# A change to a kernel

A Trainium2 kernel in raw Bass. Each change is traced through the code before it is run; then its result is given, and at the end why.

## The inputs

From the reference program:

~~~python
kernel_name = 'mk_macaron_d1_jaxref_r8_663ae5'
_drawn_inputs = setup_inputs
def setup_inputs(seed: int=0):
    np.random.seed(seed)
    _w = jnp.asarray
    def _L0_attn_setup():
        import jax, jax.numpy as jnp
        import numpy as np
        import math
        DIM_EMB = 128
        DIM_QK = 128
        DIM_V = 128
        NORM_FACT = 1.0 / math.sqrt(DIM_EMB)
        key = jax.random.key(seed)
        k0, k1, k2, k3 = jax.random.split(key, 4)
        x = jax.random.normal(k0, (4, 512, DIM_EMB), dtype=jnp.float32)
        s = 1.0 / math.sqrt(DIM_EMB)
        Wq = jax.random.uniform(k1, (DIM_QK, DIM_EMB), jnp.float32, -s, s)
        Wk = jax.random.uniform(k2, (DIM_QK, DIM_EMB), jnp.float32, -s, s)
        Wv = jax.random.uniform(k3, (DIM_V, DIM_EMB), jnp.float32, -s, s)
        return {'x': x, 'Wq': Wq, 'Wk': Wk, 'Wv': Wv}
    _L0_attn_in = _L0_attn_setup()
    def _L0_ffn_setup():
        import jax, jax.numpy as jnp
        import numpy as np
        TOP_K = 8
        key = jax.random.key(seed)
        ks = jax.random.split(key, 6)
        B, S, D, F, E = (2, 128, 128, 64, 64)
        x = jax.random.normal(ks[0], (B, S, D), dtype=jnp.float32)
        centroids = jax.random.normal(ks[1], (E, D), dtype=jnp.float32) * 0.05
        expert_biases = jnp.zeros((E,), dtype=jnp.float32)
        Ws_up = jax.random.normal(ks[2], (D, F), dtype=jnp.float32) / np.sqrt(D)
        Ws_down = jax.random.normal(ks[3], (F, D), dtype=jnp.float32) / np.sqrt(F)
        W_up = jax.random.normal(ks[4], (E, D, F), dtype=jnp.float32) / np.sqrt(D)
        W_down = jax.random.normal(ks[5], (E, F, D), dtype=jnp.float32) / np.sqrt(F)
        return {'x': x, 'centroids': centroids, 'expert_biases': expert_biases, 'Ws_up': Ws_up, 'Ws_down': Ws_down, 'W_up': W_up, 'W_down': W_down}
    _L0_ffn_in = _L0_ffn_setup()
    _d = {'L0_attn_x': _L0_attn_in['x'], 'L0_attn_Wq': _L0_attn_in['Wq'], 'L0_attn_Wk': _L0_attn_in['Wk'], 'L0_attn_Wv': _L0_attn_in['Wv'], 'L0_ffn_centroids': _L0_ffn_in['centroids'], 'L0_ffn_expert_biases': _L0_ffn_in['expert_biases'], 'L0_ffn_Ws_up': _L0_ffn_in['Ws_up'], 'L0_ffn_Ws_down': _L0_ffn_in['Ws_down'], 'L0_ffn_W_up': _L0_ffn_in['W_up'], 'L0_ffn_W_down': _L0_ffn_in['W_down']}
    _x0 = _d['L0_attn_x']
    _d['L0_attn_x'] = jax.random.normal(jax.random.fold_in(jax.random.key(seed), 1), (1, 2048, 128), dtype=_x0.dtype)
    del _x0
    return _d
def setup_inputs(seed=0):
    import zlib
    import numpy as np
    out = dict(_drawn_inputs(seed))
    spreads = {'L0_ffn_expert_biases': (0.0, 0.1)}
    factors = {}
    for name, (base, spread) in spreads.items():
        noise = np.random.default_rng([zlib.crc32(name.encode()), seed]).standard_normal(out[name].shape)
        drawn = base * np.exp(spread * noise) if base else spread * noise
        out[name] = jnp.asarray(drawn.astype(out[name].dtype))
    for name, factor in factors.items():
        out[name] = (out[name] * factor).astype(out[name].dtype)
    return out
~~~

## The kernel

This version passes the check below. Parts that the changes do not touch are left out, as marked.

~~~python
from contextlib import ExitStack
import concourse.bass as bass
from concourse import mybir
F32 = mybir.dt.float32
F32R = mybir.dt.float32r
ALU = mybir.AluOpType
ACT = mybir.ActivationFunctionType
AX = mybir.AxisListType.X
P = 128
CH = 512
TPC = CH // P
EPS = 1e-5
TOP = 8
# ... lines 14 to 19 stand in the diff
TINY = 1e-15
def macaron_kernel(nc, x_d, wup_d, wdn_d, wsup_d, wsdn_d, cent_d, bias_d, wq_d, wk_d, wv_d, out_d):
    T, D = x_d.shape
    E = cent_d.shape[1]
    F = wsup_d.shape[1]
    assert D == P and 2 * F == P and 2 * E == P and T % CH == 0
    NT = T // P
    NCH = T // CH
    PAIRS = E // 2
    UNITS = PAIRS + 1
    NQ = NT // GT
    GW = GT * P
    KB = T // CH
    NORM = 1.0 / float(D) ** 0.5
    NR = 4
    WP = 8
    PW = E * F // WP
    SP = 4
    x_v = x_d.rearrange("(t p) d -> p t d", p=P)
    out_v = out_d.rearrange("(t p) d -> p t d", p=P)
    with ExitStack() as ctx:
        def sb(name, shape, dt=F32, stack=ctx):
            return stack.enter_context(nc.sbuf_tensor(name, shape, dt))
        def sem(name):
            return ctx.enter_context(nc.semaphore(name))
        x = sb("x", [P, NT, D])
        ident = sb("ident", [P, P])
        spread = sb("spread", [P, E], F32R)
        wup = [sb("wup_hi", [P, E * F], F32R), sb("wup_lo", [P, E * F], F32R)]
        wdn = [sb("wdn_hi", [P, PAIRS, D], F32R), sb("wdn_lo", [P, PAIRS, D], F32R)]
        early = ctx.enter_context(ExitStack())
        xnT_b = [sb("xnT_hi_b", [P, 2, CH], F32R, early)]
        xn_b, cwT_b1 = sb("xn_b", [P, TPC, D], F32, early), sb("cwT_b1", [P, CH], F32R, early)
        xnT_b.append(sb("xnT_lo_b", [P, 2, CH], F32R, early))
        biased_b, aff_b = sb("biased_b", [P, TPC, E], F32, early), sb("aff_b", [P, TPC, E], F32, early)
        early.close()
        qT = [sb("qT_hi", [P, T], F32R), sb("qT_lo", [P, T], F32R)]
        kT = [sb("kT_hi", [P, T], F32R), sb("kT_lo", [P, T], F32R)]
        v = [sb("v_hi", [P, NT, D], F32R), sb("v_lo", [P, NT, D], F32R)]
        SM = E + F + 3 * D
        small = [sb("small_hi", [P, SM], F32R), sb("small_lo", [P, SM], F32R)]
        wsdn = [sb("wsdn_hi", [F, D], F32R), sb("wsdn_lo", [F, D], F32R)]
        bias = sb("bias", [P, E])
        mhalf = sb("mhalf", [P, TPC])
        cen = [s[:, 0:E] for s in small]
        wsup = [s[:, E:E + F] for s in small]
        wq, wk, wv = ([s[:, E + F + i * D:E + F + (i + 1) * D] for s in small] for i in range(3))
        cwT_0 = sb("cwT_0", [P, CH], F32R)
        stat = sb("stat", [P, 2, TPC, 6])
        mv = sb("mv", [P, 2, TPC, 2])
        rs = sb("rs", [P, 2, 4, TPC])
        rec = sb("rec", [P, TPC, E])
        sil = sb("sil", [P, TPC, E])
        rest = sb("rest", [P, TPC, E])
        top = sb("top", [P, TPC, TOP])
        wsum = sb("wsum", [P, 2, TPC])
        cw2 = sb("cw2", [P, TPC, 2 * E])
        ffn = ctx.enter_context(ExitStack())
        sel = sb("sel", [P, E, F], F32R, ffn)
        xnT_a = [sb("xnT_hi_a", [P, 2, CH], F32R, ffn), sb("xnT_lo_a", [P, 2, CH], F32R, ffn)]
        xn_a, cwT_a1 = sb("xn_a", [P, TPC, D], F32, ffn), sb("cwT_a1", [P, CH], F32R, ffn)
        biased_a, aff_a = sb("biased_a", [P, TPC, E], F32, ffn), sb("aff_a", [P, TPC, E], F32, ffn)
        silu = sb("silu", [P, NS, CH], F32, ffn)
        gated = sb("gated", [P, NG, CH], F32, ffn)
        with ExitStack() as first:
            raws = sb("raws", [P, SM], F32, first)
            rawd = sb("rawd", [F, D], F32, first)
        gpart = [sb("gpart_hi", [P, NGP, CH], F32R, ffn), sb("gpart_lo", [P, NGP, CH], F32R, ffn)]
        with ExitStack() as first:
            raw = sb("raw", [P, NR, PW], F32, first)
        x2T = [sb("x2T_hi", [P, CH], F32R, ffn), sb("x2T_lo", [P, CH], F32R, ffn)]
        yT = sb("yT", [P, CH], F32, ffn)
        xn2 = sb("xn2", [P, TPC, D], F32, ffn)
        ffn.close()
        xnT, xn, cwT = [xnT_a, xnT_b], [xn_a, xn_b], [[cwT_0, cwT_a1], [cwT_0, cwT_b1]]
        biased, aff = [biased_a, biased_b], [aff_a, aff_b]
        pT = [sb("pT_hi", [P, 2, NT, GW], F32R), sb("pT_lo", [P, 2, NT, GW], F32R)]
        prow = sb("prow", [P, T])
        pmax = sb("pmax", [P, KB])
        nmax = sb("nmax", [P, 2])
        psums = sb("psums", [P, NT, KB])
        pinv = sb("pinv", [P, 2, GT, 2])
        oT = sb("oT", [P, GW])
        bank = [ctx.enter_context(nc.psum_tensor(f"bank{i}", [P, CH], F32)) for i in range(4)]
        lrow = ctx.enter_context(nc.psum_tensor("lrow", [P, 4 * CH], F32))
        hid = [lrow[:, 0:CH], lrow[:, CH:2 * CH]]
        gate = [lrow[:, 2 * CH:3 * CH], lrow[:, 3 * CH:4 * CH]]
        yacc = [bank[0], bank[1]]
        mp, mq = bank[2], bank[3]
        tb, ob = [bank[2], bank[3]], [bank[0], bank[1]]
        s_x = [sem(f"x_in{c}") for c in range(NCH)]
        s_small, s_bias = sem("small_in"), sem("bias_in")
        s_raw = [sem(f"raw_in{i}") for i in range(NR)]
# ... lines 113 to 123 left out
        s_dve = sem("dve_step")
        p_st, p_rs, p_xn, p_xT, p_hi, p_lo = (sem("p_" + n) for n in ("stats", "rstd", "xn", "xT", "hi", "lo"))
        p_aff, p_affs, p_bias, p_max, p_sil, p_top, p_w, p_inv, p_cw, p_cwT, p_cwr = (
            sem("p_" + n) for n in ("aff", "aff_read", "biased", "max", "sil", "top", "w", "inv", "cw", "cwT", "cwT_read"))
        e_y, e_yT, e_x, e_st, e_rs, e_xn, e_xT, e_hi, e_lo = (
            sem("e_" + n) for n in ("y", "yT", "x", "stats", "rstd", "xn", "xT", "hi", "lo"))
        e_pr, e_prhi, e_prlo = sem("e_proj"), sem("e_proj_hi"), sem("e_proj_lo")
# ... lines 131 to 137 stand in the diff
            units = [u for u in range(UNITS) if on_pool(u) == pool]
            return U // UNITS * len(units) + sum(u <= U % UNITS for u in units)
        def wait_low(eng, U):
            pool = on_pool(U % UNITS)
            eng.wait_ge(s_glop if pool else s_glo, lows(U, pool))
        def flat(t):
            return t[:, :, :].rearrange("p t d -> p (t d)")
        def low_part(eng, U):
            m = P if U % UNITS else F
            eng.wait_ge(s_ghi, U + 1)
            return eng.tensor_tensor(gpart[1][0:m, U % NGP, :], gated[0:m, U % NG, :],
                                     gpart[0][0:m, U % NGP, :].bitcast(F32), ALU.subtract)
        def piece(k, part):
            w = (wup[part], flat(wdn[part]))[k % 2]
            return w[:, (k // 2) * PW:(k // 2 + 1) * PW]
# ... lines 153 to 169 stand in the diff
                sp.wait_ge(e_x, NCH + c + 1)
                sp.dma_start(out_v[:, c * TPC:(c + 1) * TPC, :], x[:, c * TPC:(c + 1) * TPC, :]).then_inc(s_out, 16)
            sp.wait_ge(s_out, 16 * NCH)
        @block.gpsimd
        def _(pool):
            steps = [0]
            def link(ins):
                steps[0] += 1
                ins.then_inc(s_pool, 1)
                pool.wait_ge(s_pool, steps[0])
            def rstd(k, n, stats, done):
                pool.wait_ge(stats, n + 1)
                ve, y, t, r = (rs[:, k, i, :] for i in range(4))
                link(nc.gpsimd.tensor_scalar(ve, mv[:, k, :, 1], EPS, None, ALU.add))
                link(nc.gpsimd.tensor_tensor(y, ve, mhalf[:, :], ALU.pow))
                link(nc.gpsimd.tensor_tensor(t, y, y, ALU.mult))
                link(nc.gpsimd.tensor_tensor(t, t, ve, ALU.mult))
                link(nc.gpsimd.tensor_scalar(t, t, -0.5, 1.5, ALU.mult, ALU.add))
                nc.gpsimd.tensor_tensor(r, y, t, ALU.mult).then_inc(done, 1)
            def piece_lo(k):
                pool.wait_ge(s_whi, k + 1)
                nc.gpsimd.tensor_tensor(piece(k, 1), raw[:, k % NR, :], piece(k, 0).bitcast(F32), ALU.subtract).then_inc(s_w, 1)
            def weights(n):
                pool.wait_ge(p_sil, n + 1)
                pool.wait_ge(p_top, n + 1)
                link(nc.gpsimd.tensor_tensor(rec[:, :, :], rec[:, :, :], sil[:, :, :], ALU.mult))
                nc.gpsimd.tensor_tensor(rec[:, :, :], rec[:, :, :], rest[:, :, :], ALU.mult).then_inc(p_w, 1)
            def normed_weights(n):
                pool.wait_ge(p_inv, n + 1)
                inv = wsum[:, 1, :].unsqueeze(2).to_broadcast([P, TPC, E])
                link(nc.gpsimd.tensor_tensor(cw2[:, :, 0:E].bitcast(F32R), rec[:, :, :], inv, ALU.mult))
                link(nc.gpsimd.tensor_tensor(rec[:, :, :], rec[:, :, :], inv, ALU.mult))
                nc.gpsimd.tensor_tensor(cw2[:, :, E:2 * E], rec[:, :, :], cw2[:, :, 0:E], ALU.subtract).then_inc(p_cw, 1)
            link(nc.gpsimd.memset(ident[:, :], 0.0))
            nc.gpsimd.affine_select(out=ident[:, :], in_=ident[:, :], compare_op=ALU.not_equal, fill=1.0,
                                    base=0, pattern=[[-1, P]], channel_multiplier=1).then_inc(s_id, 1)
            link(nc.gpsimd.memset(mhalf[:, :], -0.5))
            for f in range(2):
                for c in range(NCH):
                    n = f * NCH + c
# ... lines 210 to 224 stand in the diff
                            if u == 22:
                                weights(n + 1)
                            if u == 25:
                                normed_weights(n + 1)
                        if f == 0 and c and u == 14:
                            rstd(1, c - 1, e_st, e_rs)
# ... lines 231 to 233 left out
        def _(act):
            def silu_unit(u, n):
                U = n * UNITS + u
                m = P if u else F
                act.wait_ge(s_hid, U + 1)
                if U >= NS:
                    act.wait_ge(s_gated, U - NS + 1)
                nc.scalar.activation(silu[0:m, U % NS, :], hid[U % 2][0:m, :], ACT.Silu).then_inc(s_silu, 1)
            def hi_unit(u, n):
                U = n * UNITS + u
                m = P if u else F
# ... lines 245 to 247 left out
                nc.scalar.copy(gpart[0][0:m, U % NGP, :], gated[0:m, U % NG, :]).then_inc(s_ghi, 1)
            def pro_hi(n):
                act.wait_ge(p_xT, n + 1)
                nc.scalar.copy(xnT[n // NCH][0][:, n % 2, :], mp[:, :]).then_inc(p_hi, 1)
            def pro_sil(n):
                act.wait_ge(p_affs, n + 1)
                nc.scalar.activation(sil[:, :, :], aff[n // NCH][:, :, :], ACT.Silu).then_inc(p_sil, 1)
            def pro_cwT(n):
                act.wait_ge(p_cwT, n + 1)
                nc.scalar.copy(cwT[n // NCH][n % 2][:, :], mp[:, :]).then_inc(p_cwr, 1)
            def epi_y(n):
                act.wait_ge(s_down, (n + 1) * UNITS)
                if n:
                    act.wait_ge(e_yT, n)
                nc.scalar.mul(yT[:, :], yacc[n % 2][:, :], 0.5).then_inc(e_y, 1)
            def epi_hi(c):
                act.wait_ge(e_xT, c + 1)
# ... lines 265 to 273 stand in the diff
            def make_sel(k):
                at = slice(k * E // SP, (k + 1) * E // SP)
                nc.scalar.copy(sel[:, at, :], spread[:, at].bitcast(F32).unsqueeze(2)
                               .to_broadcast([P, E // SP, F])).then_inc(s_sel, 1)
            act.wait_ge(s_small, 16 * 6)
# ... lines 279 to 300 stand in the diff
                            if u == 12:
                                pro_hi(n + 1)
                            if u == 18:
                                pro_sil(n + 1)
                            if u == 31:
                                pro_cwT(n + 1)
                        if c:
                            if u == 5:
# ... lines 309 to 320 stand in the diff
                if f == 0:
                    def exp_bank(t, j):
                        if j == 0:
                            act.wait_ge(a_mx, t + 1)
                        if t:
                            act.wait_ge(a_t, KB * (t - 1) + j + 1)
                        nc.scalar.activation(prow[:, j * CH:(j + 1) * CH], lrow[:, j * CH:(j + 1) * CH], ACT.Exp,
                                             bias=nmax[:, t % 2:t % 2 + 1], accum_out=psums[:, t, j:j + 1]).then_inc(a_exp, 1)
                    def turn_hi(t, q):
# ... lines 330 to 332 left out
                        nc.scalar.copy(pT[0][:, t // GT % 2, 4 * q:4 * q + 4, t % GT * P:(t % GT + 1) * P],
                                       tb[q % 2][:, :].rearrange("p (k n) -> p k n", n=P)).then_inc(a_thi, 1)
                    def o_copy(g):
# ... lines 336 to 338 left out
                        nc.scalar.copy(oT[:, :], ob[g % 2][:, 0:GW]).then_inc(a_oc, 1)
# ... lines 340 to 354 left out
                    for k in range(SP):
                        make_sel(k)
# ... lines 357 to 359 left out
        def _(dve):
            steps = [0]
            def link(ins):
                steps[0] += 1
                ins.then_inc(s_dve, 1)
                dve.wait_ge(s_dve, steps[0])
            def gate_unit(u, n):
                U = n * UNITS + u
# ... lines 368 to 371 left out
                if u == 0:
                    nc.vector.tensor_copy(gated[0:F, U % NG, :], silu[0:F, U % NS, :]).then_inc(s_gated, 1)
# ... lines 374 to 376 left out
                nc.vector.tensor_tensor(gated[:, U % NG, :], silu[:, U % NS, :], gate[R % 2], ALU.mult).then_inc(s_gated, 1)
            def lo_unit(u, n):
                if not on_pool(u):
                    low_part(nc.vector, n * UNITS + u).then_inc(s_glo, 1)
            def raw_stats(k, c, tiles):
                for i in tiles:
                    ins = nc.vector.bn_stats(stat[:, k, i, :], x[:, c * TPC + i, :])
                return ins
            def stats(k, c, done, tiles=range(TPC)):
                link(raw_stats(k, c, tiles))
                for i in range(TPC):
                    ins = nc.vector.bn_aggr(mv[:, k, i, :], stat[:, k, i, :])
                ins.then_inc(done, 1)
            def normed(k, n, c, dst, ready, done, tiles=range(TPC)):
                dve.wait_ge(ready, n + 1)
                for i in tiles:
                    ins = nc.vector.tensor_scalar(dst[:, i, :], x[:, c * TPC + i, :], mv[:, k, i, 0:1],
                                                  rs[:, k, 3, i:i + 1], ALU.subtract, ALU.mult)
                if TPC - 1 in tiles:
                    ins.then_inc(done, 1)
            def pro_lo(n):
                dve.wait_ge(p_hi, n + 1)
                hi, lo = (a[:, n % 2, :] for a in xnT[n // NCH])
                nc.vector.tensor_tensor(lo, mp[:, :], hi.bitcast(F32), ALU.subtract).then_inc(p_lo, 1)
            def bc(ap):
                return ap.unsqueeze(1).to_broadcast([P, TPC, E])
            def pro_aff(n, step):
                f = n // NCH
# ... lines 405 to 415 stand in the diff
                if step == 0:
                    dve.wait_ge(p_bias, n + 1)
                    for i in range(TPC):
                        ins = nc.vector.max(top[:, i, :], b[:, i, :])
                    ins.then_inc(p_max, 1)
                if step == 1:
                    dve.wait_ge(p_max, n + 1)
                    for i in range(TPC):
                        ins = nc.vector.match_replace(rest[:, i, :], top[:, i, :], b[:, i, :], LOWEST)
                    link(ins)
# ... lines 426 to 431 stand in the diff
                link(nc.vector.tensor_scalar(wsum[:, 0, :], wsum[:, 0, :], 1e-8, None, ALU.add))
                nc.vector.reciprocal(wsum[:, 1, :], wsum[:, 0, :]).then_inc(p_inv, 1)
            def epi_x(n, c):
                dve.wait_ge(e_yT, n + 1)
                nc.vector.tensor_tensor(x[:, c * TPC:(c + 1) * TPC, :], x[:, c * TPC:(c + 1) * TPC, :],
                                        mq[:, :].rearrange("p (t d) -> p t d", d=D), ALU.add).then_inc(e_x, 1)
            def epi_lo(c):
                dve.wait_ge(e_hi, c + 1)
# ... lines 440 to 451 stand in the diff
            nc.vector.tensor_tensor(spread[:, :], ident[:, 0:E], ident[:, E:2 * E], ALU.add).then_inc(s_spread, 1)
            dve.wait_ge(s_wh, 2)
            nc.vector.tensor_tensor(small[1][:, :], raws[:, :], small[0][:, :].bitcast(F32), ALU.subtract).then_inc(s_wl, 1)
            nc.vector.tensor_tensor(wsdn[1][:, :], rawd[:, :], wsdn[0][:, :].bitcast(F32), ALU.subtract).then_inc(s_wl, 1)
            dve.wait_ge(s_bias, 16)
            for f in range(2):
                for c in range(NCH):
                    n = f * NCH + c
                    if c == 0:
                        if f == 0:
                            normed(0, n, 0, xn[f], p_rs, p_xn)
# ... lines 463 to 471 stand in the diff
                            lo_unit(*((u - 1, n) if u else (UNITS - 1, n - 1)))
                        if c + 1 < NCH:
                            if u == 0:
                                if f == 0:
                                    dve.wait_ge(s_x[c + 1], 16)
                                raw_stats(0, c + 1, (0, 1))
# ... lines 478 to 489 left out
                            if u == 18:
                                pro_top(n + 1, 0)
                            if u == 20:
                                pro_top(n + 1, 1)
                            if u == 22:
                                pro_top(n + 1, 2)
                            if u == 24:
                                pro_sum(n + 1)
                        if c:
                            if u == 9:
                                epi_x(n - 1, c - 1)
                            if f == 0:
                                if u == 10:
                                    epi_stats(c - 1)
                                if u == 16:
                                    normed(1, c - 1, c - 1, xn2, e_rs, e_xn, (0, 1))
                                if u == 17:
# ... lines 507 to 536 stand in the diff
                        link(nc.vector.tensor_scalar(pinv[:, g % 2, :, 0], pinv[:, g % 2, :, 1], NORM, None, ALU.mult))
                    def add_o(g):
                        dve.wait_ge(a_oT, g + 1)
                        inverse(g)
                        for i in range(GT):
                            ins = nc.vector.scalar_tensor_tensor(
                                out=x[:, GT * g + i, :], in0=ob[g % 2][:, GW + i * P:GW + (i + 1) * P],
                                scalar=pinv[:, g % 2, i, 0:1], in1=x[:, GT * g + i, :], op0=ALU.mult, op1=ALU.add)
                        ins.then_inc(a_x, 1)
                    for t in range(NT):
                        if t == T_XT:
                            normed(0, NCH, 0, xn[1], p_rs, p_xn)
# ... lines 549 to 557 stand in the diff
                            stats(0, 0, p_st)
                        if t == T_XT:
                            pro_lo(NCH)
                        if t == T_AFF:
                            pro_aff(NCH, 0)
                            pro_aff(NCH, 1)
                            pro_top(NCH, 0)
                    pro_top(NCH, 1)
                    pro_top(NCH, 2)
                    for j in range(KB):
                        turn_lo(NT - 1, j)
                    pro_sum(NCH)
# ... lines 570 to 573 left out
        def _(pe):
            def product(out, a, b):
                nc.tensor.matmul(out, a[0], b[1], start=True, stop=False)
                nc.tensor.matmul(out, a[1], b[0], start=False, stop=False)
                return nc.tensor.matmul(out, a[0], b[0], start=False, stop=True)
            def up(u, n):
                U = n * UNITS + u
                if n == 0 and u and (u - 1) % (PAIRS // WP) == 0:
                    pe.wait_ge(s_w, 2 * ((u - 1) // (PAIRS // WP)) + 1)
                if U >= 2:
# ... lines 584 to 589 stand in the diff
                        pe.wait_ge(s_gated, n * UNITS + u - 1 if u > 2 else n * UNITS + u - 2)
                    if n % NCH == 0 and (u - 1) % (PAIRS // SP) == 0:
                        pe.wait_ge(s_sel, n // NCH * SP + (u - 1) // (PAIRS // SP) + 1)
                    one = sel[:, 2 * u - 2:2 * u, :].rearrange("p e f -> p (e f)")
                    nc.tensor.matmul(gate[R % 2], one, cwT[n // NCH][n % 2][:, :], start=True, stop=True).then_inc(s_gate, 1)
            def down(u, n):
                U = n * UNITS + u
                m = P if u else F
                if n == 0 and u and (u - 1) % (PAIRS // WP) == 0:
                    pe.wait_ge(s_w, 2 * ((u - 1) // (PAIRS // WP)) + 2)
# ... lines 600 to 607 left out
                nc.tensor.matmul(y, w[0], g[0], start=False, stop=(u == UNITS - 1)).then_inc(s_down, 1)
            def turn(src, ps, done):
                for i in range(TPC):
                    ins = nc.tensor.transpose(ps[:, i * P:(i + 1) * P], src[:, i * P:(i + 1) * P], ident[:, :])
                ins.then_inc(done, 1)
            def pro_xT(n):
# ... lines 614 to 616 left out
                turn(flat(xn[n // NCH]), mp, p_xT)
            def pro_aff(n):
                pe.wait_ge(p_lo, n + 1)
                for i in range(TPC):
                    ins = product(mp[:, i * E:(i + 1) * E], [a[:, n % 2, i * P:(i + 1) * P] for a in xnT[n // NCH]], cen)
                ins.then_inc(p_aff, 1)
            def pro_cw(n):
                pe.wait_ge(p_cw, n + 1)
                turn(flat(cw2), mp, p_cwT)
# ... lines 626 to 632 stand in the diff
            def epi_xT(c):
                pe.wait_ge(e_xn, c + 1)
                turn(flat(xn2), mq, e_xT)
# ... lines 636 to 650 stand in the diff
                    n = f * NCH + c
                    if n == 0:
# ... lines 653 to 662 stand in the diff
                            down(UNITS - LAG + u, n - 1)
                        if c + 1 < NCH:
                            if u == 11:
                                pro_xT(n + 1)
                            if u == 14:
                                pro_aff(n + 1)
                            if u == 30:
                                pro_cw(n + 1)
                        if c:
                            if u == 8:
                                epi_yT(n - 1)
# ... lines 674 to 695 stand in the diff
                            pe.wait_ge(a_tlo, 4 * t + q - 1)
                        if q == 0 and t == T_XT:
                            pe.wait_ge(p_lo, NCH + 1)
                        if q == 0 and t == T_AFF:
                            pe.wait_ge(p_bias, NCH + 1)
                        turn(prow[:, q * CH:(q + 1) * CH], tb[q % 2], a_t)
                    def weigh(g, ks):
                        for k in ks:
# ... lines 704 to 711 left out
                            ins = nc.tensor.matmul(o, v[0][:, k, :], p[0], start=False, stop=(k == NT - 1))
                            if k == NT - 1:
                                ins.then_inc(a_o, 1)
                    def turn_o(g):
                        pe.wait_ge(a_oc, g + 1)
                        for i in range(GT):
                            ins = nc.tensor.transpose(ob[g % 2][:, GW + i * P:GW + (i + 1) * P],
                                                      oT[:, i * P:(i + 1) * P], ident[:, :])
                        ins.then_inc(a_oT, 1)
                    pe.wait_ge(e_prlo, 3 * NCH)
                    half = NT // GT
                    for t in range(NT):
                        g = t // GT
                        at = t % GT * half
# ... lines 726 to 732 stand in the diff
                                if t == T_XT:
                                    pe.wait_ge(a_tlo, 4 * (t - 1) + 3)
                                    pro_xT(NCH)
                                if t == T_AFF:
                                    pe.wait_ge(a_tlo, 4 * (t - 1) + 3)
                                    pro_aff(NCH)
# ... lines 739 to 741 left out
                    for j in range(KB):
# ... lines 743 to 747 left out
def kernel(L0_attn_x, L0_attn_Wq, L0_attn_Wk, L0_attn_Wv, L0_ffn_centroids, L0_ffn_expert_biases,
# ... lines 749 to 756 left out
    arrays = {
# ... lines 758 to 764 left out
        "wq": np.asarray(L0_attn_Wq).T,
        "wk": np.asarray(L0_attn_Wk).T,
# ... lines 767 to 775 left out
~~~

## The check

Each version is built for the chip and then run in the instruction-level simulator with its race detector on. The run must end, and the outputs must be finite and agree with the reference within bounds. A version can fail by a data race, a semaphore race, a deadlock, NaN or inf, wrong values, a read of memory that it has not written, or a refusal by the build. The simulator fills memory that was never written with NaN and refuses most reads of bytes that still belong to an earlier tile.

## Change 1, to the kernel above

~~~diff
--- before.py
+++ after.py
@@ -14,6 +14,8 @@
 LAG = 3
 NS, NG, NGP = 3, 3, 4
 GT = 2
+PRE = 8
+LEAD = 3
 T_XT, T_AFF = 13, 14
 SHARE = (0, 1, 1, 6)
 LOWEST = -3.4e38
@@ -131,7 +133,12 @@
         a_l, a_mx, a_exp, a_t, a_thi, a_tlo = (sem("a_" + n) for n in ("logits", "max", "exp", "pT", "pT_hi", "pT_lo"))
         a_o, a_oc, a_oT, a_x = (sem("a_" + n) for n in ("o", "o_copied", "oT", "x"))
         def proj_bank(c, k):
-            return lrow[:, k * CH:(k + 1) * CH] if c == NCH - 1 else mq[:, :]
+            if c == NCH - 1:
+                return (lrow[:, (KB - 1) * CH:KB * CH], bank[0][:, :], bank[1][:, :])[k]
+            return (mq, bank[0], mp)[k][:, :] if c == NCH - 2 else mq[:, :]
+        def proj_parts(c, k):
+            return [(kT[h][:, c * CH:(c + 1) * CH], qT[h][:, c * CH:(c + 1) * CH],
+                     v[h][:, c * TPC:(c + 1) * TPC, :].rearrange("p t d -> p (t d)"))[k] for h in range(2)]
         def on_pool(u):
             return u % 2 == 1
         def lows(U, pool):
@@ -153,17 +160,19 @@
         block = ctx.enter_context(nc.Block())
         @block.sync
         def _(sp):
-            for c in range(NCH):
+            def load_x(c):
                 sp.dma_start(x[:, c * TPC:(c + 1) * TPC, :], x_v[:, c * TPC:(c + 1) * TPC, :]).then_inc(s_x[c], 16)
-                if c == 0:
-                    for src, lo, n in ((cent_d, 0, E), (wsup_d, E, F), (wq_d, E + F, D),
-                                       (wk_d, E + F + D, D), (wv_d, E + F + 2 * D, D)):
-                        sp.dma_start(raws[:, lo:lo + n], src).then_inc(s_small, 16)
-                    sp.dma_start(rawd[:, :], wsdn_d).then_inc(s_small, 16)
-                    sp.dma_start(bias[:, :], bias_d.partition_broadcast(P)).then_inc(s_bias, 16)
+            load_x(0)
+            for src, lo, n in ((cent_d, 0, E), (wsup_d, E, F), (wq_d, E + F, D),
+                               (wk_d, E + F + D, D), (wv_d, E + F + 2 * D, D)):
+                sp.dma_start(raws[:, lo:lo + n], src).then_inc(s_small, 16)
+            sp.dma_start(rawd[:, :], wsdn_d).then_inc(s_small, 16)
+            sp.dma_start(bias[:, :], bias_d.partition_broadcast(P)).then_inc(s_bias, 16)
             for k in range(2 * WP):
                 if k >= NR:
                     sp.wait_ge(s_w, k - NR + 1)
+                if NR <= k < NR + NCH - 1:
+                    load_x(k - NR + 1)
                 src = (wup_d, wdn_d)[k % 2][:, (k // 2) * PW:(k // 2 + 1) * PW]
                 sp.dma_start(raw[:, k % NR, :], src).then_inc(s_raw[k % NR], 16)
             for c in range(NCH):
@@ -210,15 +219,16 @@
                     if c == 0:
                         rstd(0, n, p_st, p_rs)
                         if f == 0:
-                            for k in range(NR):
+                            for k in range(PRE):
                                 piece_lo(k)
-                        weights(n)
-                        normed_weights(n)
+                        else:
+                            weights(n)
+                            normed_weights(n)
                     for u in range(UNITS):
                         if on_pool(u):
                             low_part(nc.gpsimd, n * UNITS + u).then_inc(s_glop, 1)
-                        if n == 0 and u % 2 == 0 and NR + u // 2 < 2 * WP:
-                            piece_lo(NR + u // 2)
+                        if n == 0 and u % 2 == 0 and PRE + u // 2 < 2 * WP:
+                            piece_lo(PRE + u // 2)
                         if c + 1 < NCH:
                             if u == 4:
                                 rstd(0, n + 1, p_st, p_rs)
@@ -265,9 +275,7 @@
                 nc.scalar.copy(x2T[0][:, :], mq[:, :]).then_inc(e_hi, 1)
             def epi_proj_hi(c, k):
                 act.wait_ge(e_pr, 3 * c + k + 1)
-                dst = (qT[0][:, c * CH:(c + 1) * CH], kT[0][:, c * CH:(c + 1) * CH],
-                       v[0][:, c * TPC:(c + 1) * TPC, :].rearrange("p t d -> p (t d)"))[k]
-                nc.scalar.copy(dst, proj_bank(c, k)).then_inc(e_prhi, 1)
+                nc.scalar.copy(proj_parts(c, k)[0], proj_bank(c, k)).then_inc(e_prhi, 1)
             def piece_hi(k):
                 act.wait_ge(s_raw[k % NR], 16 * (k // NR + 1))
                 nc.scalar.copy(piece(k, 0), raw[:, k % NR, :]).then_inc(s_whi, 1)
@@ -279,22 +287,29 @@
             nc.scalar.copy(small[0][:, :], raws[:, :]).then_inc(s_wh, 1)
             nc.scalar.copy(wsdn[0][:, :], rawd[:, :]).then_inc(s_wh, 1)
             act.wait_ge(s_spread, 1)
-            for k in range(SP):
-                make_sel(k)
-            for k in range(NR):
-                piece_hi(k)
+            make_sel(0)
             for f in range(2):
                 for c in range(NCH):
                     n = f * NCH + c
                     if c == 0:
                         if f == 0:
+                            piece_hi(0)
                             pro_hi(n)
+                            for k in range(1, 6):
+                                piece_hi(k)
                             pro_sil(n)
+                            for k in range(6, PRE):
+                                piece_hi(k)
+                            for u in range(LEAD):
+                                silu_unit(u, n)
+                            for k in range(1, SP):
+                                make_sel(k)
                             pro_cwT(n)
                     for u in range(UNITS):
-                        silu_unit(u, n)
-                        if n == 0 and u % 2 == 0 and NR + u // 2 < 2 * WP:
-                            piece_hi(NR + u // 2)
+                        if n or u >= LEAD:
+                            silu_unit(u, n)
+                        if n == 0 and u % 2 == 0 and PRE + u // 2 < 2 * WP:
+                            piece_hi(PRE + u // 2)
                         if u or c:
                             hi_unit(*((u - 1, n) if u else (UNITS - 1, n - 1)))
                         if c + 1 < NCH:
@@ -309,12 +324,15 @@
                                 epi_y(n - 1)
                             if f == 0 and u == 19:
                                 epi_hi(c - 1)
-                            if f == 0 and u in (23, 26, 29):
+                            if f == 0 and u in (23, 26, 29)[:1 if c == NCH - 1 else 3]:
                                 epi_proj_hi(c - 1, (23, 26, 29).index(u))
                     if c == NCH - 1:
                         hi_unit(UNITS - 1, n)
+                        if f == 0:
+                            epi_proj_hi(c - 1, 1)
                         epi_y(n)
                         if f == 0:
+                            epi_proj_hi(c - 1, 2)
                             epi_hi(c)
                             for k in range(3):
                                 epi_proj_hi(c, k)
@@ -405,11 +423,10 @@
                 ps = mp[:, 0:TPC * E].rearrange("p (t e) -> p t e", e=E)
                 if step == 0:
                     dve.wait_ge(p_aff, n + 1)
-                    link(nc.vector.tensor_copy(rest[:, :, :], ps))
-                    link(nc.vector.tensor_tensor(rec[:, :, :], rest[:, :, :], ps, ALU.mult))
+                    link(nc.vector.tensor_scalar(rec[:, :, :], ps, 0.0, 2 * TINY, ALU.is_ge, ALU.mult))
+                    nc.vector.scalar_tensor_tensor(out=aff[f][:, :, :], in0=ps, scalar=TINY, in1=rec[:, :, :],
+                                                   op0=ALU.subtract, op1=ALU.add).then_inc(p_affs, 1)
                 else:
-                    link(nc.vector.tensor_scalar(rec[:, :, :], rec[:, :, :], TINY * TINY, 2 * TINY, ALU.is_lt, ALU.mult))
-                    nc.vector.tensor_tensor(aff[f][:, :, :], rec[:, :, :], ps, ALU.add).then_inc(p_affs, 1)
                     nc.vector.tensor_tensor(biased[f][:, :, :], ps, bc(bias[:, :]), ALU.add).then_inc(p_bias, 1)
             def pro_top(n, step):
                 b = biased[n // NCH]
@@ -426,6 +443,19 @@
                     nc.vector.tensor_tensor(rest[:, :, :], rest[:, :, :], b[:, :, :], ALU.not_equal)
                 if step == 2:
                     nc.vector.reciprocal(rec[:, :, :], aff[n // NCH][:, :, :]).then_inc(p_top, 1)
+            def first_weights(n):
+                for step in range(3):
+                    pro_top(n, step)
+                dve.wait_ge(p_sil, n + 1)
+                dve.wait_ge(p_top, n + 1)
+                link(nc.vector.tensor_tensor(rec[:, :, :], rec[:, :, :], sil[:, :, :], ALU.mult))
+                nc.vector.tensor_tensor(rec[:, :, :], rec[:, :, :], rest[:, :, :], ALU.mult).then_inc(p_w, 1)
+                pro_sum(n)
+                dve.wait_ge(p_inv, n + 1)
+                inv = wsum[:, 1, :].unsqueeze(2).to_broadcast([P, TPC, E])
+                link(nc.vector.tensor_tensor(cw2[:, :, 0:E].bitcast(F32R), rec[:, :, :], inv, ALU.mult))
+                link(nc.vector.tensor_tensor(rec[:, :, :], rec[:, :, :], inv, ALU.mult))
+                nc.vector.tensor_tensor(cw2[:, :, E:2 * E], rec[:, :, :], cw2[:, :, 0:E], ALU.subtract).then_inc(p_cw, 1)
             def pro_sum(n):
                 dve.wait_ge(p_w, n + 1)
                 link(nc.vector.tensor_reduce(wsum[:, 0, :], rec[:, :, :], AX, ALU.add))
@@ -440,12 +470,18 @@
                 nc.vector.tensor_tensor(x2T[1][:, :], mq[:, :], x2T[0][:, :].bitcast(F32), ALU.subtract).then_inc(e_lo, 1)
             def epi_proj_lo(c, k):
                 dve.wait_ge(e_prhi, 3 * c + k + 1)
-                dst = [(qT[h][:, c * CH:(c + 1) * CH], kT[h][:, c * CH:(c + 1) * CH],
-                        v[h][:, c * TPC:(c + 1) * TPC, :].rearrange("p t d -> p (t d)"))[k] for h in range(2)]
+                dst = proj_parts(c, k)
                 nc.vector.tensor_tensor(dst[1], proj_bank(c, k), dst[0].bitcast(F32), ALU.subtract).then_inc(e_prlo, 1)
             def epi_stats(c):
                 dve.wait_ge(e_x, c + 1)
                 stats(1, c, e_st)
+            def max_bank(t, j):
+                dve.wait_ge(a_l, KB * t + j + 1)
+                return nc.vector.reduce_max(pmax[:, j:j + 1], lrow[:, j * CH:(j + 1) * CH], AX)
+            def row_max(t):
+                if t >= 2:
+                    dve.wait_ge(a_exp, KB * (t - 1))
+                nc.vector.tensor_reduce(nmax[:, t % 2:t % 2 + 1], pmax[:, :], AX, ALU.max, negate=True).then_inc(a_mx, 1)
             dve.wait_ge(s_x[0], 16)
             stats(0, 0, p_st)
             dve.wait_ge(s_id, 1)
@@ -463,9 +499,7 @@
                             pro_lo(n)
                             pro_aff(n, 0)
                             pro_aff(n, 1)
-                            for step in range(3):
-                                pro_top(n, step)
-                            pro_sum(n)
+                            first_weights(n)
                     for u in range(UNITS):
                         gate_unit(u, n)
                         if u or c:
@@ -507,30 +541,31 @@
                                     normed(1, c - 1, c - 1, xn2, e_rs, e_xn, (2, 3))
                                 if u == 19:
                                     epi_lo(c - 1)
-                                if u in (23, 26, 29):
+                                if u in (23, 26, 29)[:1 if c == NCH - 1 else 3]:
                                     epi_proj_lo(c - 1, (23, 26, 29).index(u))
                     if c == NCH - 1:
                         lo_unit(UNITS - 1, n)
+                        if f == 0:
+                            epi_proj_lo(c - 1, 1)
                         epi_x(n, c)
                         if f == 0:
                             epi_stats(c)
+                            for j in range(KB - 1):
+                                max_bank(0, j)
+                            epi_proj_lo(c - 1, 2)
                             normed(1, c, c, xn2, e_rs, e_xn)
                             epi_lo(c)
-                            for k in range(3):
-                                epi_proj_lo(c, k)
+                            epi_proj_lo(c, 0)
+                            epi_proj_lo(c, 1)
+                            link(max_bank(0, KB - 1))
+                            row_max(0)
+                            epi_proj_lo(c, 2)
                 if f == 0:
                     def turn_lo(t, q):
                         dve.wait_ge(a_thi, 4 * t + q + 1)
                         at = (slice(None), t // GT % 2, slice(4 * q, 4 * q + 4), slice(t % GT * P, (t % GT + 1) * P))
                         nc.vector.tensor_tensor(pT[1][at], tb[q % 2][:, :].rearrange("p (k n) -> p k n", n=P),
                                                 pT[0][at].bitcast(F32), ALU.subtract).then_inc(a_tlo, 1)
-                    def max_bank(t, j):
-                        dve.wait_ge(a_l, KB * t + j + 1)
-                        return nc.vector.reduce_max(pmax[:, j:j + 1], lrow[:, j * CH:(j + 1) * CH], AX)
-                    def row_max(t):
-                        if t >= 2:
-                            dve.wait_ge(a_exp, KB * (t - 1))
-                        nc.vector.tensor_reduce(nmax[:, t % 2:t % 2 + 1], pmax[:, :], AX, ALU.max, negate=True).then_inc(a_mx, 1)
                     def inverse(g):
                         link(nc.vector.tensor_reduce(pinv[:, g % 2, :, 0], psums[:, GT * g:GT * (g + 1), :], AX, ALU.add))
                         link(nc.vector.reciprocal(pinv[:, g % 2, :, 1], pinv[:, g % 2, :, 0]))
@@ -549,9 +584,10 @@
                         for j in range(KB):
                             if t:
                                 turn_lo(t - 1, j)
-                            ins = max_bank(t, j)
-                        link(ins)
-                        row_max(t)
+                                ins = max_bank(t, j)
+                        if t:
+                            link(ins)
+                            row_max(t)
                         if t % GT == 1 and t // GT >= 2:
                             add_o(t // GT - 2)
                         if t == T_XT - 1:
@@ -584,6 +620,7 @@
                     pe.wait_ge(s_silu, U - 1)
                 w = [a[:, (u - 1) * P:u * P] for a in wup] if u else wsup
                 product(hid[U % 2][0:P if u else F, :], w, [a[:, n % 2, :] for a in xnT[n // NCH]]).then_inc(s_hid, 1)
+            def spread_gate(u, n):
                 if u:
                     R = n * PAIRS + u - 1
                     if R >= 2:
@@ -626,7 +663,7 @@
             def epi_yT(n):
                 pe.wait_ge(e_y, n + 1)
                 if 0 < n <= NCH:
-                    pe.wait_ge(e_prlo, 3 * n)
+                    pe.wait_ge(e_prlo, 3 * n - 2 if n == NCH - 1 else 3 * n)
                 elif n:
                     pe.wait_ge(e_x, n)
                 turn(yT, mq, e_yT)
@@ -636,15 +673,20 @@
             def epi_proj(c, k):
                 if k == 0:
                     pe.wait_ge(e_lo, c + 1)
-                elif c < NCH - 1:
+                elif c < NCH - 2:
                     pe.wait_ge(e_prlo, 3 * c + k)
                 out = proj_bank(c, k)
                 if k < 2:
-                    ins = product(out, (wq, wk)[k], [a[:, :] for a in x2T])
+                    ins = product(out, (wk, wq)[k], [a[:, :] for a in x2T])
                 else:
                     for i in range(TPC):
                         ins = product(out[:, i * D:(i + 1) * D], [a[:, i * P:(i + 1) * P] for a in x2T], wv)
                 ins.then_inc(e_pr, 1)
+            def logits(t, j):
+                if t:
+                    pe.wait_ge(a_exp, KB * (t - 1) + j + 1)
+                product(lrow[:, j * CH:(j + 1) * CH], [a[:, t * P:(t + 1) * P] for a in qT],
+                        [a[:, j * CH:(j + 1) * CH] for a in kT]).then_inc(a_l, 1)
             pe.wait_ge(s_id, 1)
             for f in range(2):
                 for c in range(NCH):
@@ -653,10 +695,14 @@
                         pro_xT(n)
                         pe.wait_ge(s_wl, 2)
                         pro_aff(n)
+                        for u in range(LEAD):
+                            up(u, n)
                         pro_cw(n)
                     pe.wait_ge(p_cwr, n + 1)
                     for u in range(UNITS):
-                        up(u, n)
+                        if n or u >= LEAD:
+                            up(u, n)
+                        spread_gate(u, n)
                         if u >= LAG:
                             down(u - LAG, n)
                         elif c:
@@ -674,22 +720,27 @@
                             if f == 0:
                                 if u == 18:
                                     epi_xT(c - 1)
-                                if u in (22, 25, 28):
+                                if u in (22, 25, 28)[:1 if c == NCH - 1 else 3]:
                                     epi_proj(c - 1, (22, 25, 28).index(u))
                     if c == NCH - 1:
                         for u in range(UNITS - LAG, UNITS):
                             down(u, n)
+                            if f == 0 and u == UNITS - LAG:
+                                epi_proj(c - 1, 1)
+                        if f == 0:
+                            pe.wait_ge(e_prlo, 3 * c - 2)
+                            logits(0, 0)
+                            logits(0, 1)
                         epi_yT(n)
                         if f == 0:
+                            logits(0, 2)
+                            epi_proj(c - 1, 2)
                             epi_xT(c)
                             for k in range(3):
                                 epi_proj(c, k)
+                            pe.wait_ge(e_prlo, 3 * c + 1)
+                            logits(0, KB - 1)
                 if f == 0:
-                    def logits(t, j):
-                        if t:
-                            pe.wait_ge(a_exp, KB * (t - 1) + j + 1)
-                        product(lrow[:, j * CH:(j + 1) * CH], [a[:, t * P:(t + 1) * P] for a in qT],
-                                [a[:, j * CH:(j + 1) * CH] for a in kT]).then_inc(a_l, 1)
                     def turn_p(t, q):
                         pe.wait_ge(a_exp, KB * t + q + 1)
                         if 4 * t + q >= 2:
@@ -726,7 +777,7 @@
                         for j, n_k in enumerate(SHARE):
                             if t:
                                 turn_p(t - 1, j)
-                            logits(t, j)
+                                logits(t, j)
                             if j == KB - 1:
                                 if t % GT == 1 and g >= 2:
                                     turn_o(g - 2)
~~~

### Trace

1. The hunks, in order.
- Constants PRE=8 and LEAD=3.
- `proj_bank` and `proj_parts`: chunk 2 uses mq, bank0, mp; chunk 3 uses lrow bank 3, bank0, bank1; k=0 becomes K and k=1 becomes Q.
- SP: x chunks 1..3 load at k=4..6.
- Pool: 8 pieces first; `weights`/`normed_weights` only for later n.
- ACT: pieces, sel and three silu units reordered; chunk 2 projection copies for k=1 and k=2 moved past the loop.
- DVE: `pro_aff` arithmetic, `first_weights`, early `max_bank`/`row_max`.
- PE: `up` split from `spread_gate`; `epi_yT` wait of 3n-2 at n=3; early `logits(0, j)`.

2. Sizes: NT=16, NCH=4, KB=4, UNITS=33, PAIRS=32, 16 pieces. No tensor is added, so space is unchanged.

3. Does the start-up deadlock? SP sends pieces 0..3, then at k=4 waits s_w>=1. Pool runs `rstd(0)` (needs DVE's first `stats`), then `piece_lo(0)` on s_whi>=1. ACT reaches `piece_hi(0)` after s_small and s_spread; DVE gives s_spread after stats and s_id. ACT `pro_hi(0)` needs PE's p_xT, which needs Pool's rstd, which comes before any piece. `piece_hi(4)` and `(5)` need s_w>=1 and 2, met by Pool alone. `pro_sil` needs p_affs, from PE's `pro_aff(0)` and DVE, neither waiting on later ACT work. `piece_hi(7)` needs s_w>=4. This part closes.

4. The lead units. PE issues up(0), up(1), up(2) before `pro_cw(0)`. up(1) waits s_w>=1; up(2) rewrites hid[0] on s_silu>=1, which is `silu_unit(0)` after pieces 6 and 7. ACT waits s_hid 1, 2, 3 and fills silu slots 0..2, with no s_gated wait since U<3. Then make_sel 1..3, then `pro_cwT` on PE's `pro_cw`, which needs DVE's p_cw; DVE needs only p_sil and its own counts. In the loop up(3) waits s_silu>=2, before hid[1] is rewritten. `spread_gate` uses R, u and n only, so the split leaves no undefined name. Gate u=9 needs s_sel>=2, already issued. Closed.

5. Remaining pieces: piece 8+j at even u=2j on ACT and Pool, the last (15) at u=14. up(17) needs s_w>=9, up(29) needs 15, down(29) needs 16. All are earlier in u. raw (8 KiB) shares bytes with x2T, yT and xn2; yT is first written by `epi_y(0)` during n=1, long after u=14 of n=0 and after PE consumed every s_w. Closed.

6. x loads: DVE waits `s_x[c + 1]` at u=0. SP issues load_x(1) after s_w>=1, which Pool gives without DVE's loop. Closed.

7. `pro_aff` step 0: rec = (ps>=0)*2·TINY, aff = (ps-TINY)+rec. At ps=0 that is TINY; at ps<0 it is ps-TINY. Never zero, and negligible elsewhere. Each instruction has one PSUM tensor input, within the Trainium skill's PSUM page, which allows VectorE at most one. rec is linked before it is read. Is rec still being read by Pool from the former chunk? DVE waits p_aff(n+1), which PE increments after `pro_cw(n)`, which waited p_cw from Pool's last read of rec. Closed. The dropped copy to rest leaves rest first written in `match_replace`, after the same wait.

8. `first_weights(0)`: rec comes from the reciprocal (p_top waited), sil from ACT (p_sil waited), rest from the `not_equal` ahead of the reciprocal. Does p_top cover rest? The Trainium skill's PSUM page gives VectorE as strict FIFO, but its VectorE page warns that program order alone does not make a read safe. Here the reciprocal's increment follows the write in that queue, and the linked multiply stands between as well. aff is read after the p_bias wait, a later instruction than its write. wsum is linked, then p_inv waited. cw2's high half is written two links before its read. Closed.

9. p_w and p_cw now have two incrementing engines. Could Pool's increment satisfy DVE's wait for 1? Pool's `weights(1)` waits p_top>=2, and `normed_weights(1)` waits p_inv>=2, both from DVE instructions issued after `first_weights(0)`. DVE's own increments are thus first. cw2 and sil rewrites are ordered through p_aff(2) and p_affs(2). Closed.

10. K/Q swap: product uses `(wk, wq)[k]`; `proj_parts` gives kT for 0 and qT for 1. Both hi and lo use the same function. Consistent.

11. Chunk 2 projections. k=0 at u=22 of n=3 goes to mq after e_lo>=3. k=1 after down(30) goes to bank0: yacc[0] belonged to n=2 and PE waited e_y>=3 in `epi_yT(2)`. n=3 accumulates in bank1, so down(31), down(32) are untouched. k=2 goes to mp: the last reader was `pro_cwT(3)`, and PE waited p_cwr>=4. The missing e_prlo wait is therefore covered.

12. Early logits. PE waits e_prlo>=7: 6 from chunks 0 and 1, plus (2,0), so kT chunks 0..2 and qT tile 0 exist. Lrow banks 0 and 1 are hid; 2 is gate[0]. down(32) waits for the low part of unit 131, which follows s_ghi, gated and silu of all units, hence every read of hid and gate. Closed.

13. `epi_yT(3)` writes mq with e_prlo>=7: the sole pending mq user was (2,0). `epi_xT(3)` then waits e_xn>=4, after DVE's `epi_x(3)` read mq. `epi_proj(3,0)` goes to lrow bank 3 after e_lo>=4. (3,1) reuses bank0: DVE's lo(2,1) precedes epi_x(3) and hence e_lo 4; ACT's read precedes that. (3,2) uses bank1, whose `epi_y(3)` reader PE awaited. `logits(0,3)` waits e_prlo>=10; DVE's order (2,1)=8, (2,2)=9, (3,0)=10 makes that exactly kT chunk 3 and bank 3 read. x2T is rewritten by `epi_hi(3)` after e_xT 4, behind (2,2) on PE, where the skill states matmuls complete in program order.

14. Deadlock at the tail? PE: (2,1), down, logits 0 and 1, yT, logits 2, (2,2), xT, (3,0..2), logits 3. ACT: hi, hi(2,1), y, hi(2,2), epi_hi, hi(3,0..2). DVE: lo, lo(2,1), x, stats, max 0..2, lo(2,2), normed, epi_lo, lo(3,0), lo(3,1), max 3, row_max, lo(3,2). Counts: e_pr 8 for hi(2,1); a_l 3 precedes (2,2); e_prhi 9 precedes normed; max 3 needs a_l 4, which needs e_prlo 10 only. The Pool call for e_rs 4 is in lines left out; its e_st partner still comes before the max calls. No cycle appears.

15. Do early pmax and nmax land on live ffn bytes? Offsets from the ffn start: sel 16K, xnT 24K, xn 26K, cwT 28K, biased and aff 30K, silu 36K, gated 42K, gpart 58K, x2T 62K, yT 64K, xn2 66K. pT ends at 64K, prow 72K, and pmax starts at 72K, beyond. prow covers xn2, but exp(0) waits a_mx 1, after logits(0,3), after `epi_xT(3)`. Closed.

16. Attention, t=0: DVE and PE skip what was already done; a_l and a_mx still count 4 and 1. t=1 logits wait a_exp>=j+1. PE waits e_prlo>=12 first, so banks 0..3 are free for tb and ob.

17. Every checked wait covers its access. The riskiest new access is `logits(0, KB - 1)` over the K projection's bank, closed by `pe.wait_ge(e_prlo, 3 * c + 1)`. The forecast is a pass, with the residual risk in the left-out lines.

Verdict before the run: it passes the check (chance of passing: 88 in 100).

### Result

The version passed the check.

## Why change 1 passed

A near version failed with a data race:

~~~text
RaceCondition: Single-core race (core 0)
READ(aff_a) without proper synchronization with prior op WRITE(aff_a) which is DVE instruction #18, but this READ is only synchronized with DVE instructions through #17.
Prior Instruction I-2669 : DVE TensorScalarPtr wait:S[dve_step]>=2 out=[dt.float32@aff_a_set:[[256, 128], [1, 256]]] in=[dt.float32@bank2_set:[[512, 128], [1, 256]], 0.000000000000001, dt.float32@rec_set:[[256, 128], [1, 256]]] op0=AluOpType.subtract reverse0=False op1=AluOpType.add reverse1=False apply_transpose=False is_tensor_scalar_addr=False is_scalar_tensor_tensor=True is_tensor_tensor_scan=False negate_second_output=False  update:S[p_aff_read]++1
[cut]
~~~

From that version to this one:

~~~diff
--- before.py
+++ after.py
@@ -445,7 +445,6 @@
                     nc.vector.reciprocal(rec[:, :, :], aff[n // NCH][:, :, :]).then_inc(p_top, 1)
             def first_weights(n):
-                pro_top(n, 2)
-                pro_top(n, 0)
-                pro_top(n, 1)
+                for step in range(3):
+                    pro_top(n, step)
                 dve.wait_ge(p_sil, n + 1)
                 dve.wait_ge(p_top, n + 1)
~~~

The near version breaks the order inside `first_weights`. The write of `aff` now ends `pro_aff` step 0 with `.then_inc(p_affs, 1)` and no `link`; step 1 adds a write of `biased` that increments `p_bias`. The reciprocal in `pro_top` step 2 reads `aff` without a wait of its own.

In the passing order, step 0 comes first and issues `dve.wait_ge(p_bias, n + 1)`. The `biased` write follows the `aff` write on the same engine, so that wait covers both.

The near version calls `pro_top(n, 2)` first, so nothing has waited past the linked `tensor_scalar`. The message fits: the write `I-2669`, DVE instruction #18, carries subtract then add and updates `p_aff_read`, while the read is synchronized only through #17. The reading instruction is cut from the message, but the printed code leaves only that reciprocal: it is the one DVE reader of `aff`, and ACT's read in `pro_sil` waits on `p_affs`, which the write itself increments.

The rule is in the message and in the VectorE page: program order on one engine does not make a read after a write safe. That page also measured one intervening DVE op as removing the stale read, and the `biased` write intervenes here, so harm on a chip from the near version is unclear (not run).

The trace in hindsight. The forecast was right. Step 8 decided it: "aff is read after the p_bias wait, a later instruction than its write" is the protection that the near version loses. Step 17 ranked `logits(0, KB - 1)` as riskiest; its guard recounts to 3·3+1 = 10, as step 13 has it. The waits 7, 10 and 12, the 16 pieces, and the 72 KiB start of `pmax` also recount as written. Step 14 rested partly on left-out lines for the Pool call behind `e_rs` 4; the pass settles that doubt for the simulator only.

To carry over. When helper steps are gathered or reordered on one VectorE queue, check for each read of a result just written which earlier wait covers that write, because a step may rely on a wait that only a sibling step issues.
